# A change to a kernel

A Trainium2 kernel in raw Bass. Each change is traced through the code before it is run; then its result is given, and at the end why.

## The inputs

From the reference program:

~~~python
kernel_name = 'mk_prb_d2_jaxref_r8_9daaf6'
~~~

The reference program's inputs, by name, type and shape:

~~~text
L0_attn_encodings: float32 [8, 512, 128]
L0_attn_attn_w: float32 [384, 128]
L0_attn_attn_b: float32 [384]
L0_attn_out_w: float32 [128, 128]
L0_attn_out_b: float32 [128]
L0_ffn_w_fc: float32 [512, 128]
L0_ffn_b_fc: float32 [512]
L0_ffn_w_proj: float32 [128, 512]
L0_ffn_b_proj: float32 [128]
L1_attn_Wq: float32 [128, 128]
L1_attn_Wkv: float32 [256, 128]
L1_attn_Wo: float32 [128, 128]
L1_ffn_Wg: float32 [8, 128, 512]
L1_ffn_Wu: float32 [8, 128, 512]
L1_ffn_Wd: float32 [8, 512, 128]
~~~

## The kernel

This version passes the check below. Parts that the changes do not touch are left out, as marked.

~~~python
from contextlib import ExitStack
import numpy as np
import concourse.bass as bass
from concourse import mybir
F32 = mybir.dt.float32
F32R = mybir.dt.float32r
BF16 = mybir.dt.bfloat16
U32 = mybir.dt.uint32
ALU = mybir.AluOpType
ACT = mybir.ActivationFunctionType
AX = mybir.AxisListType
B, N, D = 8, 512, 128
HEADS, HD = 16, 8
EXPERTS = 8
P = 128
NT = N // P
STEPS = EXPERTS * B
FFN = 512
NC = FFN // P
QBLK = 32
PARTS = 3
PLANES, HALVES = 2, 2
HEADS_A_QUAD = PLANES * HALVES
# ... lines 24 to 30 stand in the diff
IMAGE_SLOTS = (((0, 2), (0, 1)), ((1,), (2,)))
RH, LAG = 4, 3
NEG = -1.0e30
# ... lines 34 to 36 left out
TINY = 2.0 ** -126
# ... lines 38 to 51 stand in the diff
    def __init__(self, eng, sem):
        self.eng, self.sem, self.n = eng, sem, 0
    def inc(self, ins):
        self.n += 1
        return ins.then_inc(self.sem, 1)
# ... lines 57 to 94 stand in the diff
    for c in range(HEADS_A_QUAD):
        j, r = c // HALVES, c % HALVES
        v = ((g // QUADS_A_BATCH * NT + kb) * HEADS + HEADS_A_QUAD * (g % QUADS_A_BATCH) + c) * (HD + 1)
        at = EXP_AT[n] + EXP_WIDTH[n] * r + col
        ins = nc.tensor.matmul(pv_bank[VW * c:VW * c + HD + 1, N - w:N], V[:, v:v + HD + 1],
                               E[:, (PLANES * g + j) % slots, at:at + w], start=kb == 0, stop=kb == NT - 1)
    return ins
def maxima(nc, bank, mask, mx, g, n, r, j):
    for kb, col in UNITS[n]:
        w = width(kb)
        part = bank[:, col:col + w]
        ins = nc.vector.tensor_tensor_reduce(part, part, mask[:, N - w:N], 1.0, NEG, ALU.add, ALU.max,
# ... lines 107 to 113 stand in the diff
    return nc.vector.scalar_tensor_tensor(neg_part(nm, 1), mx[:, g % 2, :, :], -1.0, neg_part(nm, 0).bitcast(F32), ALU.mult, ALU.subtract)
def keep_causal(nc, E, n):
    blocks = E[:, EXP_AT[n]:EXP_AT[n] + HALVES * EXP_WIDTH[n]].rearrange("p (r c) -> p r c", r=HALVES)
    part, pattern = blocks[:, :, 0:P * len(UNITS[n])], [[0, HALVES], [0, len(UNITS[n])], [1, P]]
# ... lines 118 to 124 stand in the diff
    with ExitStack() as keep:
        def sb(name, shape, dt=F32):
            return keep.enter_context(nc.sbuf_tensor(name, shape, dt))
        ident, identb, identr, mask = sb("ident", [P, P]), sb("identb", [P, P], BF16), sb("identr", [P, P], F32R), sb("mask", [P, N], BF16)
        pairs = [keep.enter_context(nc.psum_tensor(f"bank_pair{i}", [P, 2, N], F32)) for i in range(3)]
        banks = [pairs[i // 2][:, i % 2, :] if i < 6 else keep.enter_context(nc.psum_tensor(f"bank{i}", [P, N], F32)) for i in range(8)]
# ... lines 131 to 137 stand in the diff
        attend_moe(nc, xT, acc, (wg, wu, wd), pairs, banks, (identr, mask, V, nm), stacks, st_d, o_d[1])
        finish(nc, xs, acc, ident, sel, banks, wo1, o_d[1], out)
def order_of_projections():
    first, second = [(QUADS_A_BATCH * b - 5, 0, b) for b in range(B)], [(QUADS_A_BATCH * b + 9, 1, b) for b in range(B)]
    return {(layer, b): m for m, (_, layer, b) in enumerate(sorted(first + second))}
def units_in_order():
    order = []
    for g in range(FIRST, QUADS + 7):
        b, u = g // QUADS_A_BATCH, g % QUADS_A_BATCH
        def put(unit, wanted):
            if wanted:
# ... lines 149 to 155 stand in the diff
        put(("Q", 0, b + 2), u == 3 and 0 <= b + 2 < B)
        scores_and_keys(1)
        put(("X", 1, b - 2), u == 1 and 0 <= b - 2 < B)
# ... lines 159 to 172 stand in the diff
    with ExitStack() as ctx:
        def sb(name, shape, dt=F32):
            return ctx.enter_context(nc.sbuf_tensor("l0_" + name, shape, dt))
        def sem(name):
            return ctx.enter_context(nc.semaphore("l0_" + name))
        ident, identr, mask, V, nm, sel = consts
# ... lines 179 to 182 left out
        E, O, ms = sb("E", [P, SLOTS_E, COLS]), sb("O", [P, 2, N]), sb("ms", [MAXIMA, 2, N])
        mx = sb("mx", [P, 2, NT, HEADS_A_QUAD])
# ... lines 185 to 188 left out
        stats, mv = [sb(f"stats{i}", [P, NT, 6]) for i in range(2)], [sb(f"mv{i}", [P, NT, 2]) for i in range(2)]
        veps, rstd = [sb(f"veps{i}", [P, NT]) for i in range(2)], [sb(f"rstd{i}", [P, NT]) for i in range(2)]
# ... lines 191 to 197 stand in the diff
        TILE, XB = 0, 1
        amax, magic = sb("amax", [P, 2, 16]), sb("magic", [P, 2, 16])
        shifted, quant = sb("shifted", [P, 2, 512]), sb("quant", [P, 2, 512], BF16)
        xqT, gelu, hqT = sb("xqT", [P, N], BF16), sb("gelu", [P, NT, FFN]), sb("hqT", [P, NC, P], BF16)
# ... lines 202 to 207 left out
        ident_set, set_up, pool_step, rows_set, rows_in = (sem(n) for n in ("ident_set", "set_up", "pool_step", "rows_set", "rows_in"))
        bias_split, bias_out, bias_in, bqs_ready = (sem(n) for n in ("bias_split", "bias_out", "bias_in", "bqs_ready"))
# ... lines 210 to 212 left out
        xmagic_ready, xshifted_ready, xquant_ready, xq_turned, xqT_ready = (
            sem(n) for n in ("xmagic_ready", "xshifted_ready", "xquant_ready", "xq_turned", "xqT_ready"))
        qk_ready, qk32_ready, hi_ready, lo_ready = (sem(n) for n in ("qk_ready", "qk32_ready", "hi_ready", "lo_ready"))
        parts_out = sem("parts_out0"), sem("parts_out1")
        vals_ready, V_set = [sem(f"vals_ready{i}") for i in range(2)], [sem(f"V_set{i}") for i in range(2)]
        h_ready, gelu_ready = sem("h_ready"), sem("gelu_ready")
        magic_ready, shifted_ready, quant_ready, q_turned, qT_ready, y_ready, y_added = (
            sem(n) for n in ("magic_ready", "shifted_ready", "quant_ready", "q_turned", "qT_ready", "y_ready", "y_added"))
        at_in, den_in, rden_ready, rden_out, share_in, atT_ready, ao_ready, x1_ready, xhi_ready, xlo_ready = (
            sem(n) for n in ("at_in", "den_in", "rden_ready", "rden_out", "share_in", "atT_ready", "ao_ready", "x1_ready", "xhi_ready", "xlo_ready"))
        stack_in, o_out = [sem(f"stack_in{i}") for i in range(STACKS)], [sem(f"o_out{i}") for i in range(2)]
        mrow_in, pv_set, neg_ready, nm_ready, mT_ready, mrow_ready = (
            sem(n) for n in ("mrow_in", "pv_set", "neg_ready", "nm_ready", "mT_ready", "mrow_ready"))
        S_ready, S_used, T_ready, exp_done = sem("S_ready"), sem("S_used"), sem("T_ready"), sem("exp_done")
        masked, pv_done, O_copied = sem("masked"), sem("pv_done"), sem("O_copied")
        pv_bank, C_bank = banks[6], banks[7]
# ... lines 229 to 241 stand in the diff
            return 0 <= b < B
# ... lines 243 to 245 left out
        def in_range(g):
            return 0 <= g < QUADS
        def tile_of(g):
            return g - 1 if 0 <= g - 1 < NT * B else None
        block = ctx.enter_context(nc.Block())
        @block.sync
        def _(sp):
# ... lines 253 to 260 left out
                     (out_bias[0:1, :], bpj_in), (out_bias[1:2, :], bo_in), (wo[:, :], wo_in)]
# ... lines 262 to 272 stand in the diff
                sp.wait_ge(bias_out, 16)
# ... lines 274 to 285 stand in the diff
                    sp.wait_ge(rden_out, 16 * (y + 1))
                    sp.dma_start(share[:, :], rden_d[y].unsqueeze(1).to_broadcast([HEADS, HD, N])).then_inc(share_in, 16)
# ... lines 288 to 296 stand in the diff
                    store_parts(1, b - 2, 0)
                if in_range(g + 3):
                    if g > 0:
                        sp.wait_ge(T_ready, UNITS_A_QUAD * g)
                    if (g + 3) % QUADS_A_BATCH == 0:
# ... lines 302 to 308 stand in the diff
                        sp.wait_ge(done, 16 * (QUADS_A_BATCH // 2) * (y + 1))
# ... lines 310 to 327 left out
        def _(pool):
# ... lines 329 to 348 left out
            def shift_tile(q):
                pool.wait_ge(magic_ready, WQ + q + 1)
                shift(gelu[:, q % NT, :].rearrange("p (g k) -> p g k", k=QBLK), TILE, shifted_ready)
            def lo(layer, b, i):
                m = turn_of[layer, b]
                pool.wait_ge(hi_ready, 2 * m + i + 1)
                nc.gpsimd.tensor_tensor(q_k_lo[:, m % 2, i, :], qk32[:, i, :], q_k_hi[:, m % 2, i, :].bitcast(F32), ALU.subtract).then_inc(lo_ready, 1)
# ... lines 356 to 365 left out
            def causal(g, n):
                pool.wait_ge(exp_done, UNITS_A_QUAD * g + n + 1)
# ... lines 368 to 380 stand in the diff
                nc.gpsimd.memset(V[:, :].rearrange("p (h d) -> p h d", d=HD + 1)[:, :, HD:HD + 1], 1.0).then_inc(set_up, 1)
                nc.gpsimd.memset(nm[:, :, :].bitcast(F32), 0.0).then_inc(set_up, 1)
            def sel_setup():
                nc.gpsimd.memset(sel[:, :, :], 0.0).then_inc(set_up, 1)
                for block in range(4):
                    pool.wait_ge(set_up, 5 + block)
                    nc.gpsimd.affine_select(out=sel[:, :, :], in_=sel[:, :, :], compare_op=ALU.not_equal, fill=1.0, base=-2 * HEADS * block,
                                            pattern=[[-HEADS, 2], [-1, HEADS], [0, HD]], channel_multiplier=1).then_inc(set_up, 1)
# ... lines 389 to 406 stand in the diff
                    x_lo(y2)
# ... lines 408 to 414 stand in the diff
                if u == 1 and ok(a):
# ... lines 416 to 426 left out
        def _(dve):
# ... lines 428 to 434 left out
            def unshift(buf, done):
                nc.vector.tensor_tensor(
                    quant[:, buf, :].rearrange("p (g k) -> p g k", k=QBLK),
                    shifted[:, buf, :].rearrange("p (g k) -> p g k", k=QBLK),
                    magic[:, buf, :].unsqueeze(2).to_broadcast([P, 16, QBLK]), ALU.subtract).then_inc(done, 1)
            def magic_weight(src, m):
                if m > 0:
# ... lines 442 to 448 stand in the diff
                dve.wait_ge(shifted_ready, m + 1)
# ... lines 450 to 502 left out
            def add_attention(y):
                x_b = xs[:, bass.ts(y, N)]
                dve.wait_ge(ao_ready, y + 1)
                dve.wait_ge(y_added, NT * (y + 1))
                nc.vector.tensor_tensor(x_b, bank_of("A", 1, y), x_b, ALU.add).then_inc(x1_ready, 1)
            def maxima_of(g, n):
# ... lines 509 to 523 stand in the diff
                    dve.wait_ge(mT_ready, g)
# ... lines 525 to 546 left out
            for g, b, u in steps():
                a, y1, y2, q = b + 2, b - 1, b - 2, tile_of(g)
# ... lines 549 to 560 stand in the diff
                    normalize(0, a)
# ... lines 562 to 569 left out
                if q is not None:
                    unshift_tile(WQ + q)
                if S:
                    maxima_of(g + 1, 4)
                    maxima_of(g + 1, 5)
                    negations(g + 1)
                if u == 3 and ok(y1):
                    add_attention(y1)
                if u == 0 and ok(y2):
                    statistics(1, y2)
                if u == 1 and ok(a):
                    statistics(0, a)
# ... lines 582 to 595 left out
        def _(act):
            def exp(g, n):
                at_col, w, pair = EXP_AT[n % 3], EXP_WIDTH[n % 3], PLANES * g + n // 3
                act.wait_ge(T_ready, UNITS_A_QUAD * g + n + 1)
                if n % 3 == 0 and pair >= SLOTS_E:
                    act.wait_ge(pv_done, (pair - SLOTS_E) // PLANES + 1)
                nc.scalar.activation(E[:, pair % SLOTS_E, at_col:at_col + HALVES * w].rearrange("p (r c) -> p r c", r=HALVES),
                                     pair_of("T", g, n)[:, :, 0:w], ACT.Exp).then_inc(exp_done, 1)
            def outputs(g):
                act.wait_ge(pv_done, g + 1)
                if g > 1:
                    act.wait_ge(o_out[g % 2], 16 * (g // 2))
                nc.scalar.activation(O[:, g % 2, :], pv_bank[:, :], ACT.Copy).then_inc(O_copied, 1)
# ... lines 609 to 613 left out
            def copy_xT(layer, b):
# ... lines 615 to 620 left out
                if layer == 1:
                    nc.scalar.activation(xT[0][:, bass.ts(b, N)], bank_of("X", layer, b), ACT.Copy).then_inc(xhi_ready, 1)
# ... lines 623 to 629 stand in the diff
                bank = bank_of("QK"[i], layer, b)
# ... lines 631 to 641 left out
                nc.scalar.activation(q_k_hi[:, m % 2, i, :], bank, func, **args).then_inc(hi_ready, 1)
            def values(y):
# ... lines 644 to 653 stand in the diff
            def copy_tile(q):
# ... lines 655 to 662 left out
                act.dma_start(to, source).then_inc(w_in, 16)
# ... lines 664 to 704 stand in the diff
        @block.tensor
        def _(pe):
            def begin(*unit):
# ... lines 708 to 714 stand in the diff
                        if g + 1 == 0:
# ... lines 716 to 743 stand in the diff
                pe.wait_ge(nm_ready, g + 1)
                for t in range(NT):
                    ins = nc.tensor.matmul(bank[0:MAXIMA, bass.ts(t, P)], nm[:, t, :], identr[:, :], start=True, stop=True)
                ins.then_inc(mT_ready, 1)
            def PV(g, kb):
                if kb == 0:
# ... lines 750 to 755 stand in the diff
                        pe.wait_ge(pv_set, 1)
# ... lines 757 to 759 left out
            def turn_input(layer, b):
                pe.wait_ge(xn_ready[layer], b + 1)
                begin("X", layer, b)
                bank = bank_of("X", layer, b)
                for t in range(NT):
                    ins = nc.tensor.transpose(bank[:, bass.ts(t, P)], xn[layer][:, t, :], ident[:, :])
                ins.then_inc(tr_ready[layer], 1)
            def queries(layer, b):
                if layer == 0 and b == 0:
                    pe.wait_ge(w0_in, 16 * FIRST_LOADS)
                pe.wait_ge(xnT_ready[layer], b + 1)
                begin("Q", layer, b)
                nc.tensor.matmul(bank_of("Q", layer, b), wq[layer][:, :], xnT[layer][:, :], start=True, stop=True).then_inc(qk_ready, 1)
# ... lines 773 to 799 left out
# ... lines 800 to 819 stand in the diff
# ... lines 820 to 823 left out
            def project_attention(y):
                pe.wait_ge(atT_ready, y + 1)
                begin("A", 1, y)
                bank = bank_of("A", 1, y)
                for t in range(NT):
                    ins = nc.tensor.matmul(bank[:, bass.ts(t, D)], atT[:, bass.ts(t, P)], wo[:, :], start=True, stop=True)
                ins.then_inc(ao_ready, 1)
            pe.wait_ge(ident_set, 4)
            for g, b, u in steps():
                a, y1, y2, q = b + 2, b - 1, b - 2, tile_of(g)
# ... lines 834 to 874 stand in the diff
def attend_moe(nc, xT, acc, experts, pairs, banks, consts, stacks, st_d, o_d):
    wg_in, wu_in, wd_in = experts
    with ExitStack() as ctx:
        def sb(name, shape, dt=F32):
            return ctx.enter_context(nc.sbuf_tensor("a1_" + name, shape, dt))
        def sem(name):
            return ctx.enter_context(nc.semaphore("a1_" + name))
        identr, mask, V, nm = consts
        E = sb("E", [P, SLOTS_E, COLS])
        mx = sb("mx", [P, 2, NT, HEADS_A_QUAD])
        O, ms, warm = sb("O", [P, 2, N]), sb("ms", [MAXIMA, 2, N]), sb("warm", [P, 1])
# ... lines 886 to 889 left out
        stack_in, o_out = [sem(f"stack_in{i}") for i in range(STACKS)], [sem(f"o_out{i}") for i in range(2)]
        mrow_in = sem("mrow_in")
        pv_set, neg_ready, nm_ready, mT_ready, mrow_ready = (
            sem(n) for n in ("pv_set", "neg_ready", "nm_ready", "mT_ready", "mrow_ready"))
        S_ready, S_used, T_ready, exp_done = sem("S_ready"), sem("S_used"), sem("T_ready"), sem("exp_done")
        masked, pv_done, O_copied = sem("masked"), sem("pv_done"), sem("O_copied")
        acc_set, w_in, w_hi_ready, w_lo_ready = sem("acc_set"), sem("w_in"), sem("w_hi_ready"), sem("w_lo_ready")
        g_ready, u_ready, tanh_ready, silu_ready, h_ready = (
            sem(n) for n in ("g_ready", "u_ready", "tanh_ready", "silu_ready", "h_ready"))
        h_hi_ready, h_lo_ready, acc_ready, acc_added = (sem(n) for n in ("h_hi_ready", "h_lo_ready", "acc_ready", "acc_added"))
        def in_range(g):
            return 0 <= g < QUADS
        T_banks, S_banks, pv_bank, g_bank, u_bank, d_bank = pairs[0], banks[2:4], banks[4], banks[5], banks[6], banks[7]
        M_bank = S_banks[0]
        block = ctx.enter_context(nc.Block())
# ... lines 905 to 936 left out
            def lo(q):
                pool.wait_ge(h_hi_ready, q + 1)
                nc.gpsimd.tensor_tensor(h_lo[:, q % RH, :], h[:, q % RH, :], h_hi[:, q % RH, :].bitcast(F32),
                                        ALU.subtract).then_inc(h_lo_ready, 1)
# ... lines 941 to 944 left out
            def causal(g, n):
                pool.wait_ge(exp_done, UNITS_A_QUAD * g + n + 1)
                keep_causal(nc, E[:, (PLANES * g + n // 3) % SLOTS_E, :], n % 3).then_inc(masked, 1)
# ... lines 948 to 960 left out
        def _(act):
# ... lines 962 to 978 left out
            def exp(g, n):
                at, w, pair = EXP_AT[n % 3], EXP_WIDTH[n % 3], PLANES * g + n // 3
                act.wait_ge(T_ready, UNITS_A_QUAD * g + n + 1)
                if n % 3 == 0 and pair >= SLOTS_E:
                    act.wait_ge(pv_done, (pair - SLOTS_E) // PLANES + 1)
                nc.scalar.activation(E[:, pair % SLOTS_E, at:at + HALVES * w].rearrange("p (r c) -> p r c", r=HALVES),
                                     T_banks[:, :, 0:w], ACT.Exp).then_inc(exp_done, 1)
            def outputs(g):
                act.wait_ge(pv_done, g + 1)
                if g > 1:
                    act.wait_ge(o_out[g % 2], 16 * (g // 2))
                nc.scalar.activation(O[:, g % 2, :], pv_bank[:, :], ACT.Copy).then_inc(O_copied, 1)
# ... lines 991 to 1011 left out
            outputs(QUADS - 1)
# ... lines 1013 to 1023 stand in the diff
# ... lines 1024 to 1058 left out
                        negations(g + 1)
# ... lines 1060 to 1068 stand in the diff
                if here:
                    if m == 0:
# ... lines 1071 to 1089 stand in the diff
                pe.wait_ge(nm_ready, g + 1)
                for t in range(NT):
                    ins = nc.tensor.matmul(M_bank[0:MAXIMA, bass.ts(t, P)], nm[:, t, :], identr[:, :], start=True, stop=True)
                ins.then_inc(mT_ready, 1)
            def PV(g, kb):
                if kb == 0:
                    pe.wait_ge(masked, UNITS_A_QUAD * (g + 1))
                    if g > 0:
                        pe.wait_ge(O_copied, g)
                ins = values_by_probs(nc, pv_bank, V, E, g, kb, SLOTS_E)
                if kb == NT - 1:
                    ins.then_inc(pv_done, 1)
# ... lines 1102 to 1152 left out
        def sb(name, shape, dt=F32):
            return ctx.enter_context(nc.sbuf_tensor("f_" + name, shape, dt))
# ... lines 1155 to 1162 left out
        block = ctx.enter_context(nc.Block())
# ... lines 1164 to 1215 left out
def kernel(L0_attn_encodings, L0_attn_attn_w, L0_attn_attn_b, L0_attn_out_w, L0_attn_out_b, L0_ffn_w_fc, L0_ffn_b_fc,
# ... lines 1217 to 1223 stand in the diff
    arrays = {
# ... lines 1225 to 1240 left out
~~~

## The check

Each version is built for the chip and then run in the instruction-level simulator with its race detector on. The run must end, and the outputs must be finite and agree with the reference within bounds. A version can fail by a data race, a semaphore race, a deadlock, NaN or inf, wrong values, a read of memory that it has not written, or a refusal by the build. The simulator fills memory that was never written with NaN and refuses most reads of bytes that still belong to an earlier tile.

## Change 1, to the kernel above

~~~diff
--- before.py
+++ after.py
@@ -24,7 +24,7 @@
 QUADS_A_BATCH = HEADS // HEADS_A_QUAD
 QUADS = QUADS_A_BATCH * B
 SLOTS = 3
-SLOT_ROWS, MROWS = SLOTS * HD, 4
+SLOT_ROWS, MROWS = SLOTS * HD, 2
 ROWS = SLOT_ROWS + MROWS
 HALF, GROUP = P // 2, P // 4
 MAXIMA = HEADS_A_QUAD * 2
@@ -38,14 +38,15 @@
 VW = 32
 UNITS = [[(0, 0)], [(1, 128), (3, 0)], [(2, 0)]]
 UNITS_A_QUAD = PLANES * len(UNITS)
+SCORE_ORDER = (3, 4, 5, 0, 1, 2)
 SCORES = HALVES * UNITS_A_QUAD
 EXP_WIDTH = (512, 512, 256)
 EXP_AT = (0, 1024, 2048)
 COLS = 2560
 SLOTS_E = 3
-STACKS, STACKS_A_BUFFER = 4, 2
+STACKS = 4
 FIRST, WQ, FIRST_LOADS, SMALL_LOADS, PART_STORES = -7, 2, 4, 14, 16 * 6
-STACK_LOADS, MAX_LOADS = 16 * HALVES, 16 * HALVES
+STACK_LOADS, MAX_LOADS = 16 * HEADS_A_QUAD, 16 * MROWS
 def width(kb):
     return N - P * kb
 class Steps:
@@ -57,38 +58,36 @@
     def ready(self):
         self.eng.wait_ge(self.sem, self.n)
         self.eng.nop(nofuse=True)
-def row_of(g, r):
-    return HALF * r + GROUP * (g % STACKS_A_BUFFER)
-def buffer_of(stacks, g):
-    return stacks[g // STACKS_A_BUFFER % len(stacks)]
+def row_of(r, j):
+    return HALF * r + GROUP * j
 def load_stacks(sp, stacks, st_d, g, done):
-    image, st = st_d[g // QUADS_A_BATCH, g % QUADS_A_BATCH], buffer_of(stacks, g)
-    for r in range(HALVES):
-        row = row_of(g, r)
-        sp.dma_start(st[row:row + SLOT_ROWS, :, :, :].bitcast(F32), image[SLOT_ROWS * r:SLOT_ROWS * (r + 1)]).then_inc(done, 16)
+    image, st = st_d[g // QUADS_A_BATCH, g % QUADS_A_BATCH], stacks[g % STACKS]
+    for head in range(HEADS_A_QUAD):
+        row = GROUP * head
+        sp.dma_start(st[row:row + SLOT_ROWS, :, :].bitcast(F32), image[head]).then_inc(done, 16)
 def load_maxima(sp, stacks, ms, g, done):
-    st = buffer_of(stacks, g)
-    for r in range(HALVES):
-        row = row_of(g, r) + SLOT_ROWS
-        rows = ms[MROWS * r:MROWS * (r + 1), g % 2, :].unsqueeze(1).to_broadcast([MROWS, PLANES, N])
-        sp.dma_start(st[row:row + MROWS, :, 0, :].bitcast(F32), rows).then_inc(done, 16)
+    st = stacks[g % STACKS]
+    for part in range(MROWS):
+        rows = ms[HEADS_A_QUAD * part:HEADS_A_QUAD * (part + 1), g % 2, :]
+        sp.dma_start(st[SLOT_ROWS + part:P:GROUP, 0, :].bitcast(F32), rows).then_inc(done, 16)
 def store_outputs(sp, o_d, O, g, done):
     b, u = g // QUADS_A_BATCH, g % QUADS_A_BATCH
     sp.dma_start(o_d[b, HEADS_A_QUAD * u:HEADS_A_QUAD * (u + 1)].rearrange("c k n -> (c k) n"), O[:, g % 2, :]).then_inc(done, 16)
 def spread(nc, bank, sel, rden, b):
     rows = slice(2 * HEADS * (b // 2), 2 * HEADS * (b // 2 + 1))
     return nc.tensor.matmul(bank[:, :], sel[rows, b % 2, :], rden[rows, :], start=True, stop=True)
-def scores(nc, bank, stacks, g, r, block, first, last):
-    j, t, col = block
-    w, st, rows = P * (t + 1), buffer_of(stacks, g), slice(row_of(g, r), row_of(g, r) + SLOT_ROWS)
-    return nc.tensor.matmul(bank[:, col:col + w], st[rows, j, 0, bass.ts(t, P)], st[rows, j, 1, 0:w], start=first, stop=last)
-def keys_by_queries(nc, bank, stacks, g, r, j, block):
+def scores(nc, bank, st, r, j, block, first, last):
     kb, col = block
-    w, st, rows = width(kb), buffer_of(stacks, g), slice(row_of(g, r), row_of(g, r) + ROWS)
-    return nc.tensor.matmul(bank[:, col:col + w], st[rows, j, 1, bass.ts(kb, P)], st[rows, j, 0, N - w:N], start=True, stop=True)
-def keep_warm(nc, pair, identb, mask):
-    for r in range(HALVES):
-        nc.tensor.matmul(pair[:, r, :], identb[:, :], mask[:, :], start=True, stop=True)
+    t, w, rows = NT - 1 - kb, width(kb), slice(row_of(r, j), row_of(r, j) + SLOT_ROWS)
+    return nc.tensor.matmul(bank[:, col:col + w], st[rows, 0, bass.ts(t, P)], st[rows, 1, 0:w], start=first, stop=last)
+def keys_by_queries(nc, bank, st, r, j, block):
+    kb, col = block
+    w, rows = width(kb), slice(row_of(r, j), row_of(r, j) + ROWS)
+    return nc.tensor.matmul(bank[:, col:col + w], st[rows, 1, bass.ts(kb, P)], st[rows, 0, N - w:N], start=True, stop=True)
+def keep_warm(nc, bank, identr):
+    columns = identr[:, :].unsqueeze(1).to_broadcast([P, NT, P])
+    for _ in range(2):
+        nc.tensor.matmul(bank[:, :], identr[:, :], columns, start=True, stop=True)
 def values_by_probs(nc, pv_bank, V, E, g, kb, slots):
     n, col = next((n, col) for n, unit in enumerate(UNITS) for block, col in unit if block == kb)
     w = width(kb)
@@ -107,7 +106,7 @@
                                              mx[:, g % 2, NT - 1 - kb, PLANES * r + j:PLANES * r + j + 1])
     return ins
 def neg_part(nm, part):
-    return nm[:, :, :].rearrange("p t (h c) -> p t h c", h=HEADS_A_QUAD)[:, :, :, part]
+    return nm[:, :, HEADS_A_QUAD * part:HEADS_A_QUAD * (part + 1)]
 def negate(nc, nm, mx, g):
     return nc.vector.tensor_scalar(neg_part(nm, 0), mx[:, g % 2, :, :], -1.0, None, ALU.mult)
 def negate_rest(nc, nm, mx, g):
@@ -118,7 +117,7 @@
     return nc.gpsimd.affine_select(out=part, in_=part, compare_op=ALU.is_ge, fill=0.0, base=0, pattern=pattern, channel_multiplier=-1)
 def build(nc, x, wq0, wk0, wv0, bq0, bk0, bv0, wo0, bo0, w_fc, b_fc, w_proj, b_proj,
           wq1, wk1, wv1, wo1, wg, wu, wd, out):
-    st_d = nc.dram_tensor("stack_d", [B, QUADS_A_BATCH, HALVES * SLOT_ROWS, PLANES, 2, N], F32, kind="Internal").ap()
+    st_d = nc.dram_tensor("stack_d", [B, QUADS_A_BATCH, HEADS_A_QUAD, SLOT_ROWS, 2, N], F32, kind="Internal").ap()
     o_d = [nc.dram_tensor(f"o{layer}_d", [B, HEADS, VW, N], F32, kind="Internal").ap() for layer in range(2)]
     rden_d = nc.dram_tensor("rden_d", [B, HEADS, N], F32, kind="Internal").ap()
     fb_d = nc.dram_tensor("fc_bias_parts_d", [PARTS, FFN], BF16, kind="Internal").ap()
@@ -131,7 +130,7 @@
         V, nm = sb("V", [P, B * NT * HEADS * (HD + 1)]), sb("nm", [P, NT, MAXIMA], F32R)
         xs, sel = sb("xs", [P, B * N]), sb("sel", [P, 2, P])
         xT = sb("xT_hi", [P, B * N], F32R), sb("xT_lo", [P, B * N], F32R)
-        stacks = [sb(f"st{i}", [P, PLANES, 2, N], F32R) for i in range(STACKS // STACKS_A_BUFFER)]
+        stacks = [sb(f"st{i}", [P, 2, N], F32R) for i in range(STACKS)]
         layer0(nc, pairs, banks, (ident, identr, mask, V, nm, sel), identb, xs, xT, stacks, st_d, o_d[0], rden_d, fb_d,
                ((wq0, wk0, wv0, bq0, bk0, bv0), (wq1, wk1, wv1)), wo0, (x, w_fc, b_fc, w_proj, b_proj, bo0))
         acc = sb("acc", [P, B * N])
@@ -149,7 +148,7 @@
                 order.append(unit)
         def scores_and_keys(n):
             put(("S", g + 1, n), 0 <= g + 1 < QUADS)
-            put(("T", g, n), 0 <= g < QUADS)
+            put(("T", g - 1, n + 3) if n < 3 else ("T", g, n - 3), 0 <= (g - 1 if n < 3 else g) < QUADS)
         scores_and_keys(0)
         put(("V", 0, b + 1), u == 0 and 0 <= b + 1 < B)
         put(("K", 1, b - 2), u == 2 and 0 <= b - 2 < B)
@@ -159,14 +158,12 @@
         put(("V", 1, b - 2), u == 2 and 0 <= b - 2 < B)
         put(("K", 0, b + 2), u == 3 and 0 <= b + 2 < B)
         scores_and_keys(2)
+        put(("X", 0, b + 2), u == 2 and 0 <= b + 2 < B)
         scores_and_keys(3)
+        put(("A", 1, b - 1), u == 3 and 0 <= b - 1 < B)
         scores_and_keys(4)
         scores_and_keys(5)
-        put(("F", b, 0), u == 0 and 0 <= b < B)
-        put(("F", b, 1), u == 0 and 0 <= b < B)
         put(("Q", 1, b - 2), u == 1 and 0 <= b - 2 < B)
-        put(("X", 0, b + 2), u == 2 and 0 <= b + 2 < B)
-        put(("A", 1, b - 1), u == 3 and 0 <= b - 1 < B)
         put(("M", g + 1, 0), 0 <= g + 1 < QUADS)
     return order
 def layer0(nc, pairs, banks, consts, identb, xs, xT, stacks, st_d, o_d, rden_d, fb_d, weights, wo_in, ffn):
@@ -191,7 +188,7 @@
         xn, xnT = [sb(f"xn{i}", [P, NT, D]) for i in range(2)], [sb(f"xnT{i}", [P, N]) for i in range(2)]
         qk32 = sb("qk32", [P, 2, N])
         q_k_hi, q_k_lo = sb("q_k_hi", [P, 2, 2, N], F32R), sb("q_k_lo", [P, 2, 2, N], F32R)
-        st_rows = sb("st_rows", [MROWS, PLANES, N])
+        st_rows = sb("st_rows", [HEADS_A_QUAD, N])
         wfc, wpj = sb("wfc", [P, FFN], BF16), sb("wpj", [P, NC, D], BF16)
         bfc = sb("bfc", [PARTS, FFN], BF16)
         out_bias, ones, onesb = sb("out_bias", [2, D]), sb("ones", [2, P]), sb("onesb", [PARTS, P], BF16)
@@ -229,13 +226,14 @@
         order = units_in_order()
         place = {unit: i for i, unit in enumerate(order)}
         QT = C_bank[:, 0:N // 2].bitcast(BF16)
+        def h_bank(t):
+            return (pv_bank, C_bank)[t % 2]
         def pair_of(*unit):
             return pairs[place[unit] % 3]
         def bank_of(*unit):
             return pairs[place[unit] % 3][:, 0, :]
         def read_out(kind, i, n):
             return {"S": (S_used, UNITS_A_QUAD * i + n + 1), "T": (exp_done, UNITS_A_QUAD * i + n + 1), "M": (mrow_ready, i + 1),
-                    "F": (gelu_ready, 2 * i + n + 1),
                     "Q": (hi_ready, 2 * turn_of.get((i, n), 0) + 1), "K": (hi_ready, 2 * turn_of.get((i, n), 0) + 2),
                     "V": (V_set[i % 2], n + 1), "X": ((xnT_ready[0], xhi_ready)[i % 2], n + 1), "A": (x1_ready, n + 1)}[kind]
         def ok(b):
@@ -262,11 +260,10 @@
             for to, source in small:
                 sp.dma_start(to, source).then_inc(w_in, 16)
             load_x(1, B, x_rest_in)
-            sp.wait_ge(rows_set, 3)
-            for g in range(STACKS):
-                for r in range(HALVES):
-                    row = row_of(g, r) + SLOT_ROWS
-                    sp.dma_start(buffer_of(stacks, g)[row:row + MROWS, :, 1, :].bitcast(F32), st_rows[:, :, :]).then_inc(rows_in, 16)
+            sp.wait_ge(rows_set, 1)
+            for st in stacks:
+                for part in range(MROWS):
+                    sp.dma_start(st[SLOT_ROWS + part:P:GROUP, 1, :].bitcast(F32), st_rows[:, :]).then_inc(rows_in, 16)
             def bring_bias():
                 sp.wait_ge(bias_split, 1)
                 sp.dma_start(fb_d.rearrange("(o a) n -> o a n", o=1), bfc_parts[:, :, :]).then_inc(bias_out, 16)
@@ -274,12 +271,11 @@
                 sp.dma_start(bfc[:, :], fb_d).then_inc(bias_in, 16)
             def store_parts(layer, b, i):
                 m = turn_of[layer, b]
-                halves = st_d[b].rearrange("u (r s) j i n -> (u r) (s j) i n", r=HALVES)
+                heads = st_d[b].rearrange("u h s i n -> (u h) s i n")
                 for part, (parts, ready) in enumerate(((q_k_hi, hi_ready), (q_k_lo, lo_ready))):
                     sp.wait_ge(ready, 2 * m + i + 1)
                     for slot in IMAGE_SLOTS[part][i]:
-                        row = slot * HD * PLANES
-                        sp.dma_start(halves[:, row:row + HD * PLANES, i, :], parts[:, m % 2, i, :].bitcast(F32)).then_inc(parts_out[m % 2], 16)
+                        sp.dma_start(heads[:, HD * slot:HD * (slot + 1), i, :], parts[:, m % 2, i, :].bitcast(F32)).then_inc(parts_out[m % 2], 16)
             for g, b, u in steps():
                 y = b - 1
                 if u == 3 and ok(y):
@@ -288,9 +284,9 @@
                 if in_range(g):
                     sp.wait_ge(mrow_ready, g + 1)
                     load_maxima(sp, stacks, ms, g, mrow_in)
-                if in_range(g - 1):
-                    sp.wait_ge(O_copied, g)
-                    store_outputs(sp, o_d, O, g - 1, o_out[(g - 1) % 2])
+                if in_range(g - 2):
+                    sp.wait_ge(O_copied, g - 1)
+                    store_outputs(sp, o_d, O, g - 2, o_out[g % 2])
                 if u == 0 and ok(b + 1):
                     store_parts(0, b + 1, 1)
                 if u == 2 and ok(b - 2):
@@ -302,7 +298,7 @@
                         m = turn_of[0, (g + 3) // QUADS_A_BATCH]
                         sp.wait_ge(parts_out[m % 2], PART_STORES * (m // 2 + 1))
                     if g + 3 < STACKS:
-                        sp.wait_ge(rows_in, 16 * HALVES * STACKS)
+                        sp.wait_ge(rows_in, 16 * MROWS * STACKS)
                     load_stacks(sp, stacks, st_d, g + 3, stack_in[(g + 3) % STACKS])
                 if u == 1 and ok(y):
                     for done in o_out:
@@ -368,13 +364,7 @@
                 keep_causal(nc, E[:, (PLANES * g + n // 3) % SLOTS_E, :], n % 3).then_inc(masked, 1)
             def rest_of_setup():
                 nc.gpsimd.memset(mask[:, :], 0.0).then_inc(set_up, 1)
-                nc.gpsimd.memset(st_rows[:, :, :], 1.0).then_inc(rows_set, 1)
-                pool.wait_ge(rows_set, 1)
-                for plane in range(PLANES):
-                    part = st_rows[:, plane, :]
-                    pool.wait_ge(rows_set, plane + 1)
-                    nc.gpsimd.affine_select(out=part, in_=part, compare_op=ALU.is_ge, fill=0.0, base=1 if plane == 0 else -2,
-                                            pattern=[[0, N]], channel_multiplier=-1 if plane == 0 else 1).then_inc(rows_set, 1)
+                nc.gpsimd.memset(st_rows[:, :], 1.0).then_inc(rows_set, 1)
                 pool.wait_ge(set_up, 1)
                 nc.gpsimd.affine_select(out=mask[:, N - P:N], in_=mask[:, N - P:N], compare_op=ALU.is_ge, fill=NEG,
                                         base=0, pattern=[[-1, P]], channel_multiplier=1).then_inc(set_up, 1)
@@ -389,18 +379,20 @@
                 pool.wait_ge(set_up, 9)
             for g, b, u in steps():
                 a, y1, y2, q = b + 2, b - 1, b - 2, tile_of(g)
+                if in_range(g - 1):
+                    causal(g - 1, 3)
                 if u == 2 and ok(y2):
                     lo(1, y2, 0)
+                if u == 3 and ok(a):
+                    lo(0, a, 0)
+                if in_range(g - 1):
+                    causal(g - 1, 4)
+                if q is not None:
+                    shift_tile(q)
+                if in_range(g - 1):
+                    causal(g - 1, 5)
                 if u == 3 and ok(y1):
                     divide(y1)
-                if q is not None:
-                    shift_tile(q)
-                if in_range(g):
-                    causal(g, 0)
-                if u == 3 and ok(a):
-                    lo(0, a, 0)
-                if in_range(g):
-                    causal(g, 1)
                 if u == 2 and ok(y2):
                     lo(1, y2, 1)
                 if u == 1 and ok(y2):
@@ -408,7 +400,7 @@
                 if u == 3 and ok(a):
                     lo(0, a, 1)
                 if in_range(g):
-                    for n in range(2, UNITS_A_QUAD):
+                    for n in range(3):
                         causal(g, n)
                 if u == 0 and ok(y2):
                     rstd_of(1, y2)
@@ -442,7 +434,7 @@
                     dve.wait_ge(quant_ready, m)
                 magic_of(src, TILE, magic_ready)
             def magic_tile(q):
-                dve.wait_ge(gelu_ready, 2 * (q // NT) + q % NT // 2 + 1)
+                dve.wait_ge(gelu_ready, q + 1)
                 dve.wait_ge(quant_ready, WQ + q)
                 magic_of(gelu[:, q % NT, :].rearrange("p (g k) -> p g k", k=QBLK), TILE, magic_ready)
             def unshift_tile(m):
@@ -509,15 +501,12 @@
                 dve.wait_ge(S_ready, UNITS_A_QUAD * g + n + 1)
                 if n == 0 and g > 1:
                     dve.wait_ge(nm_ready, g - 1)
-                if n < 4:
-                    t, j = NT - 1 - n % 2, n // 2
+                pair, j = pair_of("S", g, n), n // 3
+                for kb, col in UNITS[n % 3]:
+                    t = NT - 1 - kb
                     out = mx[:, g % 2, t, :].rearrange("p (r j) -> p r j", j=PLANES)[:, :, j]
-                    src = pair_of("S", g, n)[:, :, 0:P * (t + 1)]
-                else:
-                    t = 5 - n
-                    out = mx[:, g % 2, t, :]
-                    src = pair_of("S", g, n)[:, :, :].rearrange("p r (j c) -> p (r j) c", j=PLANES)[:, :, 0:P * (t + 1)]
-                nc.vector.tensor_reduce(out, src, AX.X, ALU.max).then_inc(S_used, 1)
+                    ins = nc.vector.tensor_reduce(out, pair[:, :, col:col + width(kb)], AX.X, ALU.max)
+                ins.then_inc(S_used, 1)
             def negations(g):
                 dve.wait_ge(S_used, UNITS_A_QUAD * (g + 1))
                 if g > 0:
@@ -549,12 +538,12 @@
                 S = in_range(g + 1)
                 if S:
                     maxima_of(g + 1, 0)
-                if q is not None:
-                    magic_tile(q)
                 if u == 0 and ok(b + 1):
                     values(b + 1)
                 if S:
                     maxima_of(g + 1, 1)
+                if q is not None:
+                    magic_tile(q)
                 if u == 1 and ok(y2):
                     normalize(1, y2)
                 if u == 2 and ok(a):
@@ -623,7 +612,7 @@
             def copy_xq(a):
                 act.wait_ge(xq_turned, a + 1)
                 if a > 0:
-                    act.wait_ge(h_ready, 2 * a)
+                    act.wait_ge(h_ready, NT * a)
                 nc.scalar.activation(xqT[:, :], QT, ACT.Copy).then_inc(xqT_ready, 1)
             def parts(layer, b, i):
                 m = turn_of[layer, b]
@@ -644,10 +633,13 @@
                 act.wait_ge(vals_ready[1], y + 1)
                 heads = V[:, bass.ds(y * NT * HEADS * (HD + 1), NT * HEADS * (HD + 1))].rearrange("p (h d) -> p h d", d=HD + 1)
                 nc.scalar.activation(heads[:, :, 0:HD], bank_of("V", 1, y).rearrange("p (h d) -> p h d", d=HD), ACT.Copy).then_inc(V_set[1], 1)
-            def gelus(a, half):
-                act.wait_ge(h_ready, 2 * a + half + 1)
-                act.wait_ge(shifted_ready, WQ + (NT * (a - 1) + 2 * half + 2 if a > 0 else 0))
-                nc.scalar.activation(gelu[:, 2 * half:2 * half + 2, :], pair_of("F", a, half)[:, :, :], ACT.Gelu).then_inc(gelu_ready, 1)
+            def gelus(a, t):
+                act.wait_ge(h_ready, NT * a + t + 1)
+                if a > 0:
+                    act.wait_ge(shifted_ready, WQ + NT * (a - 1) + t + 1)
+                else:
+                    act.wait_ge(shifted_ready, WQ)
+                nc.scalar.activation(gelu[:, t, :], h_bank(t)[:, :], ACT.Gelu).then_inc(gelu_ready, 1)
             def copy_qT(dst, m):
                 act.wait_ge(q_turned, m + 1)
                 nc.scalar.activation(dst, QT, ACT.Copy).then_inc(qT_ready, 1)
@@ -664,41 +656,42 @@
             for g, b, u in steps():
                 a, y1, y2, q = b + 2, b - 1, b - 2, tile_of(g)
                 if in_range(g - 1):
-                    outputs(g - 1)
-                if in_range(g):
-                    exp(g, 0)
+                    exp(g - 1, 3)
                 if u == 2 and ok(y2):
                     parts(1, y2, 1)
                 if u == 3 and ok(a):
                     parts(0, a, 0)
-                if in_range(g):
-                    exp(g, 1)
+                if in_range(g - 1):
+                    exp(g - 1, 4)
                 if u == 1 and ok(y2):
                     copy_xT(1, y2)
                 if u == 2 and ok(y2):
                     values(y2)
                 if u == 3 and ok(a):
                     parts(0, a, 1)
+                if in_range(g - 1):
+                    exp(g - 1, 5)
+                if u == 2 and ok(a):
+                    copy_xT(0, a)
                 if in_range(g):
-                    exp(g, 2)
+                    exp(g, 0)
                 if u == 2 and ok(b + 1):
                     copy_xq(b + 1)
                 if in_range(g):
-                    exp(g, 3)
-                    exp(g, 4)
+                    exp(g, 1)
                 if q is not None:
                     copy_tile(q)
                 if in_range(g):
-                    exp(g, 5)
+                    exp(g, 2)
+                if in_range(g - 1):
+                    outputs(g - 1)
                 if u == 1 and ok(y2):
                     parts(1, y2, 0)
-                if u == 2 and ok(a):
-                    copy_xT(0, a)
                 if in_range(g + 1):
                     copy_mrow(g + 1)
                 if u == 0 and ok(b):
-                    gelus(b, 0)
-                    gelus(b, 1)
+                    for t in range(NT):
+                        gelus(b, t)
                 if g == FIRST + 3:
                     copy_qT(wfc[:, :], 0)
                     copy_qT(wpj[:, :, :].rearrange("p c n -> p (c n)"), 1)
@@ -708,7 +701,8 @@
                 if place[unit] >= 3:
                     pe.wait_ge(*read_out(*order[place[unit] - 3]))
             def scores_and_keys(g, n):
-                more, here = in_range(g + 1), in_range(g)
+                back, m = (g - 1, n + 3) if n < 3 else (g, n - 3)
+                more, here = in_range(g + 1), in_range(back)
                 if more:
                     if n == 0:
                         pe.wait_ge(stack_in[(g + 1) % STACKS], STACK_LOADS * ((g + 1) // STACKS + 1))
@@ -716,28 +710,35 @@
                             pe.wait_ge(set_up, 2)
                     begin("S", g + 1, n)
                 if here:
-                    if n == 0:
-                        pe.wait_ge(mrow_in, MAX_LOADS * (g + 1))
-                    begin("T", g, n)
-                t = NT - 1 - n % 2 if n < 4 else 5 - n
-                score_blocks = [(n // 2, t, 0)] if n < 4 else [(j, t, j * N // PLANES) for j in range(PLANES)]
-                key_blocks = UNITS[n % 3]
+                    if m == 0:
+                        pe.wait_ge(mrow_in, MAX_LOADS * (back + 1))
+                    begin("T", back, m)
+                score_blocks, key_blocks = UNITS[n % 3], UNITS[m % 3]
                 for k in range(2):
                     for r in range(HALVES):
                         if more and k < len(score_blocks):
-                            scores(nc, pair_of("S", g + 1, n)[:, r, :], stacks, g + 1, r, score_blocks[k], k == 0, False)
+                            scores(nc, pair_of("S", g + 1, n)[:, r, :], stacks[(g + 1) % STACKS], r, n // 3, score_blocks[k], k == 0, False)
                     for r in range(HALVES):
                         if here and k < len(key_blocks):
-                            ins = keys_by_queries(nc, pair_of("T", g, n)[:, r, :], stacks, g, r, n // 3, key_blocks[k])
+                            ins = keys_by_queries(nc, pair_of("T", back, m)[:, r, :], stacks[back % STACKS], r, m // 3, key_blocks[k])
                             if r == HALVES - 1 and k == len(key_blocks) - 1:
                                 ins.then_inc(T_ready, 1)
                 if more:
-                    blocks, w = len(score_blocks), P * (t + 1)
                     for r in range(HALVES):
-                        diagonal = pair_of("S", g + 1, n)[:, r, :].rearrange("p (j c) -> p j c", j=blocks)[:, :, w - P:w]
-                        part = mask[:, N - P:N].unsqueeze(1).to_broadcast([P, blocks, P])
+                        tiles = pair_of("S", g + 1, n)[:, r, :].rearrange("p (a c) -> p a c", c=P)
+                        diagonal = (tiles[:, 3:4, :], tiles[:, 0:4:3, :], tiles[:, 1:2, :])[n % 3]
+                        part = mask[:, N - P:N].unsqueeze(1).to_broadcast([P, len(score_blocks), P])
                         ins = nc.tensor.matmul(diagonal, identb[:, :], part, start=False, stop=True)
                     ins.then_inc(S_ready, 1)
+            def fill(g, n):
+                if in_range(g) and (g % QUADS_A_BATCH != 1 or n > 1):
+                    if g > 1:
+                        pe.wait_ge(O_copied, g - 1)
+                    else:
+                        pe.wait_ge(pv_set, 1)
+                    if g % QUADS_A_BATCH == 1:
+                        pe.wait_ge(gelu_ready, NT * (g // QUADS_A_BATCH) + 3)
+                    keep_warm(nc, pv_bank, identr)
             def maxima_rows(g):
                 begin("M", g, 0)
                 bank = bank_of("M", g, 0)
@@ -750,6 +751,7 @@
                     pe.wait_ge(masked, UNITS_A_QUAD * (g + 1))
                     if g % QUADS_A_BATCH == 0:
                         pe.wait_ge(V_set[0], g // QUADS_A_BATCH + 1)
+                        pe.wait_ge(gelu_ready, NT * (g // QUADS_A_BATCH) + 3)
                     if g > 0:
                         pe.wait_ge(O_copied, g)
                     else:
@@ -800,20 +802,26 @@
             def turn_tile(q, xq_copied):
                 pe.wait_ge(quant_ready, WQ + q + 1)
                 pe.wait_ge(xqT_ready, xq_copied)
+                if q % NT == 0:
+                    pe.wait_ge(gelu_ready, q + NT)
                 if q > 0:
                     pe.wait_ge(y_added, q)
                 turn_quant(TILE, q_turned)
-            def fc(a, half):
-                pe.wait_ge(xqT_ready, a + 1)
-                if a == 0:
-                    pe.wait_ge(bias_in, 16)
-                begin("F", a, half)
-                pair = pair_of("F", a, half)
-                for r in range(2):
-                    t = 2 * half + r
-                    nc.tensor.matmul(pair[:, r, :], xqT[:, bass.ts(t, P)], wfc[:, :], start=True, stop=False)
-                    ins = nc.tensor.matmul(pair[:, r, :], onesb[:, :], bfc[:, :], start=False, stop=True)
-                ins.then_inc(h_ready, 1)
+            def fc(a, t):
+                if t == 0:
+                    pe.wait_ge(xqT_ready, a + 1)
+                    if a == 0:
+                        pe.wait_ge(bias_in, 16)
+                        pe.wait_ge(pv_set, 1)
+                    else:
+                        pe.wait_ge(O_copied, QUADS_A_BATCH * a)
+                elif t == 1:
+                    if a > 0:
+                        pe.wait_ge(y_added, NT * a)
+                else:
+                    pe.wait_ge(gelu_ready, NT * a + t - 1)
+                nc.tensor.matmul(h_bank(t)[:, :], xqT[:, bass.ts(t, P)], wfc[:, :], start=True, stop=False)
+                nc.tensor.matmul(h_bank(t)[:, :], onesb[:, :], bfc[:, :], start=False, stop=True).then_inc(h_ready, 1)
             def proj(q):
                 pe.wait_ge(qT_ready, WQ + q + 1)
                 y = C_bank[:, 0:D]
@@ -834,41 +842,51 @@
                 scores_and_keys(g, 0)
                 if u == 0 and ok(b + 1):
                     values(0, b + 1)
+                if u == 1 and ok(b):
+                    fc(b, 2)
                 if u == 2 and ok(y2):
                     keys(1, y2)
                 if u == 3 and ok(a):
                     queries(0, a)
+                fill(g, 1)
                 scores_and_keys(g, 1)
+                if u == 1 and ok(b):
+                    fc(b, 3)
                 if u == 1 and ok(y2):
                     turn_input(1, y2)
                 if u == 2 and ok(y2):
                     values(1, y2)
                 if u == 3 and ok(a):
                     keys(0, a)
+                fill(g, 2)
                 scores_and_keys(g, 2)
+                if u == 2 and ok(a):
+                    turn_input(0, a)
+                fill(g, 3)
+                scores_and_keys(g, 3)
                 if u == 2 and ok(b + 1):
                     turn_x(b + 1)
-                scores_and_keys(g, 3)
+                if u == 3 and ok(y1):
+                    project_attention(y1)
                 scores_and_keys(g, 4)
+                if in_range(g - 1):
+                    PV(g - 1, 0)
+                    PV(g - 1, 1)
                 if q is not None:
                     turn_tile(q, min(b + 2 if u >= 2 else b + 1, B))
                 scores_and_keys(g, 5)
+                if in_range(g - 1):
+                    PV(g - 1, 2)
+                    PV(g - 1, 3)
                 if q is not None:
                     proj(q)
+                if u == 1 and ok(y2):
+                    queries(1, y2)
+                if in_range(g + 1):
+                    maxima_rows(g + 1)
                 if u == 0 and ok(b):
                     fc(b, 0)
                     fc(b, 1)
-                if u == 1 and ok(y2):
-                    queries(1, y2)
-                if u == 2 and ok(a):
-                    turn_input(0, a)
-                if u == 3 and ok(y1):
-                    project_attention(y1)
-                if in_range(g + 1):
-                    maxima_rows(g + 1)
-                if in_range(g):
-                    for kb in range(NT):
-                        PV(g, kb)
                 if g == FIRST + 3:
                     turn_weight(0)
                     turn_weight(1)
@@ -1013,11 +1031,12 @@
         @block.vector
         def _(dve):
             nc.vector.memset(pv_bank[:, :], 0.0).then_inc(pv_set, 1)
-            def unit(g, n):
-                if n == 0 and g > 1:
+            def unit(g, i):
+                n = SCORE_ORDER[i]
+                if i == 0 and g > 1:
                     dve.wait_ge(nm_ready, g - 1)
                 for r in range(HALVES):
-                    dve.wait_ge(S_ready, SCORES * g + 2 * n + r + 1)
+                    dve.wait_ge(S_ready, SCORES * g + 2 * i + r + 1)
                     maxima(nc, S_banks[r], mask, mx, g, n % 3, r, n // 3).then_inc(S_used, 1)
             def negations(g):
                 dve.wait_ge(S_used, SCORES * (g + 1))
@@ -1060,9 +1079,10 @@
             add_acc(STEPS - 1)
         @block.tensor
         def _(pe):
-            def scores_and_keys(g, n, m):
+            def scores_and_keys(g, i, m):
+                n = None if i is None else SCORE_ORDER[i]
                 more, here = n is not None and in_range(g + 1), m is not None and in_range(g)
-                if more and n == 0:
+                if more and i == 0:
                     pe.wait_ge(stack_in[(g + 1) % STACKS], STACK_LOADS * ((g + 1) // STACKS + 1))
                     if g + 1 > 0:
                         pe.wait_ge(mrow_ready, g + 1)
@@ -1071,19 +1091,19 @@
                         pe.wait_ge(mrow_in, MAX_LOADS * (g + 1))
                     if g > 0 or m > 0:
                         pe.wait_ge(exp_done, UNITS_A_QUAD * g + m)
-                score_blocks = [(n // 3, NT - 1 - kb, col) for kb, col in UNITS[n % 3]] if more else []
+                score_blocks = UNITS[n % 3] if more else []
                 key_blocks = UNITS[m % 3] if here else []
                 for k in range(2):
                     for r in range(HALVES):
                         if k < len(score_blocks):
-                            if k == 0 and n > 0:
-                                pe.wait_ge(S_used, SCORES * (g + 1) + 2 * n + r - 1)
-                            ins = scores(nc, S_banks[r], stacks, g + 1, r, score_blocks[k], True, True)
+                            if k == 0 and i > 0:
+                                pe.wait_ge(S_used, SCORES * (g + 1) + 2 * i + r - 1)
+                            ins = scores(nc, S_banks[r], stacks[(g + 1) % STACKS], r, n // 3, score_blocks[k], True, True)
                             if k == len(score_blocks) - 1:
                                 ins.then_inc(S_ready, 1)
                     for r in range(HALVES):
                         if k < len(key_blocks):
-                            ins = keys_by_queries(nc, T_banks[:, r, :], stacks, g, r, m // 3, key_blocks[k])
+                            ins = keys_by_queries(nc, T_banks[:, r, :], stacks[g % STACKS], r, m // 3, key_blocks[k])
                             if r == HALVES - 1 and k == len(key_blocks) - 1:
                                 ins.then_inc(T_ready, 1)
             def maxima_rows(g):
@@ -1217,7 +1237,7 @@
            L0_ffn_w_proj, L0_ffn_b_proj, L1_attn_Wq, L1_attn_Wkv, L1_attn_Wo, L1_ffn_Wg, L1_ffn_Wu, L1_ffn_Wd):
     import concourse.bacc as bacc
     from concourse.bass_utils import run_bass_kernel_spmd
-    rows = np.arange(D).reshape(QUADS_A_BATCH, PLANES, HALVES, HD).transpose(0, 2, 3, 1).reshape(-1)
+    rows = np.arange(D).reshape(QUADS_A_BATCH, PLANES, HALVES, HD).transpose(0, 2, 1, 3).reshape(-1)
     w = np.asarray(L0_attn_attn_w).reshape(HEADS, 3, HD, D).transpose(1, 0, 2, 3).reshape(3, D, D)
     bias = np.asarray(L0_attn_attn_b).reshape(HEADS, 3, HD).transpose(1, 0, 2).reshape(3, D)
     kv = np.asarray(L1_attn_Wkv).reshape(2, D, D)
~~~

### Trace

1. Hunks in order.
- Constants: MROWS 4→2, ROWS 28→26, SCORE_ORDER, STACKS 4 over four buffers, STACK_LOADS 64, MAX_LOADS 32.
- Helpers: row_of(r, j) = 64r+32j; load_stacks is four DMAs; load_maxima is two partition-strided DMAs; scores and keys_by_queries use one head per row group; keep_warm uses identr into one bank; neg_part is now contiguous.
- Build: st_d [B,4,4,24,2,N]; stacks are four [P,2,N].
- units_in_order: T is shifted by three units; F leaves; X0 and A move.
- layer0: st_rows [4,N]; h_bank (pv_bank, C_bank); store_parts; store_outputs one step later; rows_set target; pool, vector, scalar and tensor loops reordered; gelu per tile.
- attend_moe: SCORE_ORDER for S. Kernel: row permutation.

2. Row layout. New `rows` transposes (quad, plane, half, hd) with (0,2,1,3): order is quad, half, plane, hd. Partition = quad*32 + (2r+j)*8 + hd. In store_parts, `st_d[b].rearrange("u h s i n -> (u h) s i n")` gives 16 heads × 8 rows × N from 128 partitions, so head index 2r+j and row s match. load_stacks places head h at row 32h = 64r+32j = row_of(r,j). The channel c = j,r with j=c//2 in PV is the original head order, which the host permutation's PLANES-then-HALVES input agrees with. Strides: u and h merge since h is contiguous within u. This closes.

3. Semaphore counts for loads. Four DMAs × 16 = 64 = STACK_LOADS. load_maxima two × 16 = 32 = MAX_LOADS. rows_in: 4 stacks × 2 × 16 = 128 = 16*MROWS*STACKS. PART_STORES 96: IMAGE_SLOTS holds 3+3 slots, 6 stores, unchanged. rows_set has one increment and wait 1.

4. Maxima rows. `st[SLOT_ROWS+part:P:GROUP, 0]`: partitions 24,56,88,120 and 25,57,89,121, four each; source ms rows 4*part..4*part+3. nm column is 4*part + c, and mx's c is `PLANES*r+j` = 2r+j, so stack row 32(2r+j) gets its own maximum. neg_part(nm,0) is [P,NT,4], matching mx[:, g%2]. MAXIMA 8 rows. Plane 1 (keys) holds ones at both rows. Contraction over 26 rows adds max_hi + max_lo negated. Closes. Matmul operand row groups start at 0/32/64/96: 26 rows fit in one quadrant.

5. Row tiles and PSUM. The Trainium skill (PSUM) says different row tiles may not write one bank × quadrant at once. In unit n, r=0 and r=1 write different banks of a pair. Score blocks k=0 and k=1 have the same r and j, so the same row group. S and T are in different pairs. The mask matmul (128 rows) follows into the same bank in queue order; overlap of a 32-row tile with a full-array matmul shares row group, and the old form had the same kind of sequence. In the old n=4,5 j blocks used the same rows, so nothing new arises here. Does unit n=2 to n=3 (j changes row group) reach one bank? It can come back to the same pair, but then only behind `begin`'s wait on the earlier unit's reader.

6. Accumulation flags in S. Scores for n%3==1: blocks (1,128) width 384, columns 128..511, start=True; then (3,0) width 128, start=False. The first clears the bank's bits, so the second overwrites columns 0..127 with bit clear. Then diagonals start=False add. Diagonal for kb=0: t=3, width 512, last tile 3. n%3=1: tile for kb=1 with t=2, columns 128..511, diagonal at 384..511 = tile 3; kb=3 with t=0, tile 0. `0:4:3` gives tiles 0 and 3. kb=2: t=1, width 256, diagonal tile 1. All match; the part has two blocks for n%3==1 and one otherwise. maxima_of: each kb reads col:col+width, out mx[t, r, j]. Two reduces, the last increments; the vector queue is in order.

7. Order of units against PE order. Within step g: scores 0; V0 at u==0; K1 at u==2; Q0 at u==3; scores 1; X1 (u1), V1 (u2), K0 (u3); scores 2; X0 (u2); scores 3; A (u3); scores 4, 5; Q1 (u1); M. The PE calls agree: turn_input(0,a) after 2, project after 3, queries(1) after 5, then maxima_rows. `begin` waits for the unit three earlier. range(FIRST, QUADS+7) covers g=QUADS for the trailing T units.

8. Does a begin wait close a cycle? Take S(g+1,0): order …T(g-1,3). In step g the sequence is S0,T3',S1,T4',S2,T5',S3,T0,S4,T1,S5,T2,M. Vector order S0..S5, negations, with PE's M after negations. S4 is three after T0's predecessor S3 … S5 needs T0 exp, T0 needs mrow_in for g, loaded early in step g once mrow_ready g+1 comes from the scalar's copy_mrow at the end of step g-1. Scalar order exp3',4',5',0,1,2,outputs(g-1),copy_mrow matches. exp(g,0) takes pair 2g, slots 3: waits pv_done for (2g-3)//2+1 = g-1, PV(g-2), done in step g-1. exp(g-1,3), pair 2g-1: waits (2g-4)//2+1 = g-1: same. PV(g-1) needs masked 6g: causal(g-1,3..5) on pool at the start of step g. PV(g-1) waits O_copied ≥ g-1, from outputs(g-2) in step g-1. Closes.

9. Scalar against PE at u==2: copy_xT(0,a) sits after exp5' and before exp(g,0). PE's turn_input(0,a) comes after scores 2, needing xn_ready from vector normalize(0,a), printed between maxima 1 and 2-ish; it needs no later PE work. For u==2, turn_x sits after scores 3, and copy_xq after exp(g,0), which needs T(g,0) issued in scores 3. Closes.

10. The pv/C sharing. C_bank: xq turn, tile turns, y, and h for t odd. fc(b,1) at the end of u=0 waits y_added ≥ 4b; tile q at u=0 is g-1=4b-1, proj issued in that step, y_added 4b. The xq turn (u==2 of the previous batch) is read by then through xqT_ready. fc(b,0) into pv_bank waits O_copied ≥ 4b: PV(4b-1) occurs in this step g=4b, outputs(g-1) on scalar follows exp(g,2), before gelus. fc(b,2) in step g=4b+1 waits gelu_ready 4b+1; fc(b,3) waits 4b+2. Scalar gelus(b,0..3) run at the end of step u=0, so scalar blocks in gelus(b,2) until PE's step 4b+1 reaches fc(b,2), after scores_and_keys(g+1,0), which begins S(4b+2,0) and T(4b,3). Does PE need scalar first?

11. At step 4b+1 PE's S(·,0) begin waits for the unit three before: order end of step 4b: S5,T2,M. At u=0 no Q follows. So S0 waits T2's predecessor S5 (S_used), T3' waits exp T2 (done before gelus). fc(b,2) then issues; fill(g,1) is skipped for u==1 with n≤1. S1 waits M: mrow_ready, copy_mrow before gelus. T4' waits S0 used. fc(b,3) needs gelu 4b+2, available. Vector: maxima(S0), S1, then magic_tile(q=4b) needs gelu 4b+1: available. T5' waits S1-ish units, or X1. No exp3' is needed before fc(b,3): T4' begin waits S0. X1 begin waits T3' exp, but it follows fc(b,3) in PE. Closes.

12. gelus(b,t) for b>0 waits shifted_ready 2+4(b-1)+t+1; t=3 needs tile 4b-1's shift, on pool at step 4b between causal 4 and 5, needing magic_tile(4b-1) with gelu ready long before. Closes.

13. fill for u=1, n=2,3: waits gelu_ready 4b+3 (pv_bank's t=2 read). fill(g,2) at u==1 follows fc(b,3); gelu 3 is available from scalar. At other u, fill(g,n) waits O_copied ≥ g-1, i.e. outputs(g-2) done, before PV(g-1,0) with start per column. At u=0 fill waits the same. fills precede PV with start=True at kb 0: columns overwritten; rows outside 9 of each 32-row group keep identity fill values, finite. PV rows of O beyond 9 are copied but unused. At g=1, fill waits pv_set, then gelu 3. At g=0, pv_set. identr is float32r as both operands.

14. turn_tile: q%4==0 waits gelu_ready q+4, so C_bank's h(3) is read. It precedes transposing at step g=q+1=4b+1. Turn_x at step u==2 into QT: y_added covered by the unprinted turn_x body? Previously turn_x came before scores 3, also after proj of the previous tile; its body is left out. At g=-2 no tiles exist. For b=0, fc(0,1) has no C_bank wait beyond xqT_ready 1; turn weights at FIRST+3=-4 are copied with qT_ready, and vector/scalar's scalar queue order puts copy_qT before copy_xq. Closes.

15. store_outputs g-2 at step g: O_copied ≥ g-1; o_out[g%2] matches. outputs(g-1) at step g waits o_out[(g-1)%2] ≥ 16*((g-1)//2), the store of g-3, issued in step g-1. At u==1, y=b-1: sp waits for both o_out 16*2*(y+1)=32b; the last quad 4b-1 is stored at step 4b+1, just above in the loop. Its copy occurred at step 4b. Closes. SP's store at step g waits only step g-1 work.

16. Stack reuse. load_stacks(g+3) overwrites buffer (g-1)%4 in step g, waiting T_ready ≥ 6g, i.e. T(g-1,5), now issued in step g's scores 2. S(g+3) is needed at step g+2. SP then blocks until mid-step g; what PE needs from SP in step g, such as mrow_in(g), is issued earlier. Scores of g-1 precede T. At u==1, read of stacks parts_out fits. Vector negations: SCORE_ORDER in attend_moe gives S units 3,4,5,0,1,2; PE and vector use the same i, and S_used count 2i+r-1 matches the reuse of S_banks[r] after unit i-1: value 12(g+1)+2(i-1)+r+1 = 12(g+1)+2i+r-1. Closes.

17. attend_moe row tiles: S_banks[r] between unit i=2 (j=1) and i=3 (j=0) change row group, but S_used lies between. T_banks from m=2 to 3 lies behind exp_done. The unprinted sites of scores_and_keys keep their positional form.

18. Forecast: the riskiest access is the pv_bank/C_bank sharing among fc, fill and PV, closed by `pe.wait_ge(gelu_ready, NT * (g // QUADS_A_BATCH) + 3)` and the O_copied waits. No printed line leads to a failure; left-out bodies leave some risk.

Verdict before the run: it passes the check (chance of passing: 72 in 100).

### Result

The version deadlocked.

~~~text
DeadlockException: Deadlock detected!
simulate(): machine quiescent with 19 timeline(s) still parked — deadlock:
  core 0 I-1740: parked on SemWait { wait: SyncWait { sync_type: semaphore, id: 170, ant_name: Some("l0_S_ready"), wait_mode: sem_ge_imm, wait_value: Some(54), wait_reg: None }, receive_overhead_ns: 7 }
  core 0 I-215: parked on SemWait { wait: SyncWait { sync_type: semaphore, id: 169, ant_name: Some("l0_mrow_ready"), wait_mode: sem_ge_imm, wait_value: Some(9), wait_reg: None }, receive_overhead_ns: 0 }
  core 0 I-3166: parked on SemWait { wait: SyncWait { sync_type: semaphore, id: 172, ant_name: Some("l0_T_ready"), wait_mode: sem_ge_imm, wait_value: Some(45), wait_reg: None }, receive_overhead_ns: 8 }
  core 0 I-4938: parked on SemWait { wait: SyncWait { sync_type: semaphore, id: 155, ant_name: Some("l0_x1_ready"), wait_mode: sem_ge_imm, wait_value: Some(1), wait_reg: None }, receive_overhead_ns: 12 }
  core 0 I-805: parked on SemWait { wait: SyncWait { sync_type: semaphore, id: 173, ant_name: Some("l0_exp_done"), wait_mode: sem_ge_imm, wait_value: Some(45), wait_reg: None }, receive_overhead_ns: 35 }
[cut]
~~~

## Trying a fix

Vector waits for `l0_S_ready` 54 = 6·8+5+1, unit S(8,5); tensor waits for `l0_x1_ready` 1. Scalar's `l0_T_ready` 45 and pool's `l0_exp_done` 45 stand for T(7,2), and sync's `l0_mrow_ready` 9 lies behind them. Step 7 has u=3, b=1. The change moved A(1,0) before `scores_and_keys(4)`, so the order is S3, T0, A, S4, T1, S5. `begin` holds S5 for the unit three earlier, A, hence for `add_attention(0)`. Vector runs that only after `maxima_of(g + 1, 5)` and `negations`: a cycle. The attention addition must precede vector's wait for S5. After `maxima_of(g + 1, 4)` is the latest such place, and S4's own bank wait is for S3. Moving A back would undo the change. The other printed units show no such inversion.

~~~diff
--- before.py
+++ after.py
@@ -561,8 +561,9 @@
                 if S:
                     maxima_of(g + 1, 4)
+                if u == 3 and ok(y1):
+                    add_attention(y1)
+                if S:
                     maxima_of(g + 1, 5)
                     negations(g + 1)
-                if u == 3 and ok(y1):
-                    add_attention(y1)
                 if u == 0 and ok(y2):
                     statistics(1, y2)
~~~

Tensor issues A before S4, so `add_attention` gets `ao_ready` without needing S5, and its tiles were added by step 4y+4. `x1_ready` then releases S5. It still runs when S is false, and `statistics(1, y2)` stays later. No count or space changes. The main risk is the layer-1 stages from step 8 on, which the deadlock hid, and races or wrong values in the rest of the large change. Chance of passing: 80 in 100.

The patched version passed the check.

The pass confirms the cycle and its cure, though the patched version was not run on a chip. It keeps every line of the change, but maxima 5 and the negations now stand behind the attention addition at u = 3. "Moving A back would undo the change" says too much: it would take back only one of the change's moves. Moving A and `project_attention` after `scores_and_keys(4)` should also serve; its bank would next go to M. "Tiles were added by step 4y+4" rests on a left-out line; `proj(q)` is printed.

## Why change 1 failed

The rule is the code's own: banks rotate by three, and `begin` waits on `read_out(*order[place[unit] - 3])`. A queue that frees a bank must do so before it waits for the unit that takes that bank next.

Before the change, A followed S5 and T5; its pair was next wanted by T(8,0), for which vector did not wait before `add_attention`. A chip would hang too: the waits are real, and the Trainium skill (Debugging Trainium Hangs) lists unsatisfiable semaphore waits as a cause.

The trace in hindsight. Step 7 put A after `scores_and_keys(3)`, wrote "The PE calls agree", but did not count on from A. Agreement between `units_in_order` and the PE calls says nothing about the engine that reads the bank out. Step 8 then took "Vector order S0..S5, negations" without placing `add_attention` in it. Step 9 tested u == 2 and step 11 u == 1; no step followed the bank waits through u == 3.

Step 8 also miscounts S4. When neither X0 nor A intervenes, three before S(g+1,4) is T(g-1,5), and at u = 2 it is X(0,b+2); S3 is three before it only at u = 3, because A stands between. That very shift was the hint. By the same shift, "S5 needs T0 exp" is the bank wait of S5 only when no A intervenes; at u = 3 that wait is on A, and T0's exp is needed through T1, which stands earlier in the queue. Step 11 has a harmless slip of the same kind: with X1 in the order, T5' waits on T4', not on X1. The risk named in step 18, the shared pv_bank and C_bank, is not where the run stopped, and the patched version passed with it untouched.

To carry over. When a unit moves within a rotating-bank order, find the unit that next takes its bank. Then check, on the queue of the engine that frees it, that the freeing instruction does not come after a wait on that later unit or on anything that depends on it, for every value of the step phase that includes the moved unit. Do the same for the neighbours whose place three earlier or later the move has shifted.
